# A change to a kernel

A Trainium2 kernel in Tile for eight cores. Each change is traced through the code before it is run; then its result is given, and at the end why.

## The inputs

From the reference program:

~~~python
kernel_name = 'mk_hybrid_d1_jaxref_r8_1bcb6a'
~~~

The reference program's inputs, by name, type and shape, before any split over the cores:

~~~text
L0_attn_a_hidden_states: bfloat16 [4, 512, 256]
L0_attn_a_Wq: bfloat16 [256, 256]
L0_attn_a_bq: bfloat16 [256]
L0_attn_a_Wk: bfloat16 [256, 256]
L0_attn_a_bk: bfloat16 [256]
L0_attn_a_Wv: bfloat16 [256, 256]
L0_attn_a_bv: bfloat16 [256]
L0_attn_a_Wo: bfloat16 [256, 256]
L0_attn_a_bo: bfloat16 [256]
L0_attn_a_latent_keys: bfloat16 [64, 256]
L0_attn_b_Wq: bfloat16 [256, 256]
L0_attn_b_Wk: bfloat16 [256, 256]
L0_attn_b_Wv: bfloat16 [256, 256]
L0_attn_b_Wo: bfloat16 [256, 256]
L0_attn_b_Wg1: bfloat16 [8, 256]
L0_attn_b_Wg2: bfloat16 [256, 8]
L0_attn_b_o_norm_weight: bfloat16 [8]
L0_ffn_Wsh_up: bfloat16 [2, 256, 128]
L0_ffn_Wsh_down: bfloat16 [2, 128, 256]
L0_ffn_Wrt_up: bfloat16 [16, 256, 128]
L0_ffn_Wrt_down: bfloat16 [16, 128, 256]
L0_ffn_W_router: bfloat16 [256, 16]
~~~

## The kernel

This version passes the check below. Lines that stand in the diff are not repeated here, as marked.

~~~python
import math
import numpy as np
import ml_dtypes
import concourse.bass as bass
from concourse import mybir
from concourse.replica_groups import get_cc_xor_peer_info
F32 = mybir.dt.float32
BF16 = mybir.dt.bfloat16
F16 = mybir.dt.float16
ALU = mybir.AluOpType
ACTF = mybir.ActivationFunctionType
AX = mybir.AxisListType
BIG = 1e30
MASK16 = 60000.0
N_EXP = 16
PTW = 768
OFF_A, OFF_B = 64, 576
Q_LO = (0, 64, 128, 192)
def input_shard_spec():
    return {"L0_attn_a_hidden_states": (("core_a", "core_b"), None, None)}
def _parity_tables():
    inv = 1.0 / 10000.0 ** (np.arange(0, 8, 2, dtype=np.float32) / np.float32(8))
    out = np.zeros((2, 128, 128), np.float32)
    r = np.arange(128)
    for p in range(2):
        for t in range(2):
            chunk = 2 * (4 * t + r // 32) + p
            pos = (chunk * 32 + r % 32).astype(np.float32)
            f = pos[:, None] * inv[None, :].astype(np.float32)
            c, s = np.cos(f), np.sin(f)
            sc = np.float32(1.0 / math.sqrt(8))
            out[p, :, 32 + t * 8:32 + t * 8 + 8] = np.concatenate([c, c], 1) * sc
            out[p, :, 48 + t * 8:48 + t * 8 + 8] = np.concatenate([-s, s], 1) * sc
            for n in range(16):
                b, w = n // 4, n % 4
                kc = 2 * (2 * b + w % 2) + (p if w < 2 else 1 - p)
                out[p, :, t * 16 + n] = np.where(kc == chunk, BIG, np.where(kc > chunk, -BIG, 0.0))
        for b in range(4):
            w = r // 32
            kc = 2 * (2 * b + w % 2) + np.where(w < 2, p, 1 - p)
            pos = (kc * 32 + r % 32).astype(np.float32)
            f = pos[:, None] * inv[None, :].astype(np.float32)
            c, s = np.cos(f), np.sin(f)
            out[p, :, 64 + b * 8:64 + b * 8 + 8] = np.concatenate([c, c], 1)
            out[p, :, 96 + b * 8:96 + b * 8 + 8] = np.concatenate([-s, s], 1)
    return out
def _const_tables():
    r = np.arange(128)
    ident = np.eye(128, dtype=np.float32)
    tri = np.where(np.arange(64)[None, :] >= (r % 64)[:, None], 3.0e38, 0.0)
    ind = (r[:, None] // 32 == np.arange(4)[None, :]) / 32.0
    m8 = (r[:, None] // 16 == np.arange(8)[None, :]) * 1.0
    m16 = (r[:, None] // 8 == np.arange(16)[None, :]) * 1.0
    kc = np.zeros((128, 4, 24), np.float32)
    for b in range(4):
        kc[r, b, 4 * b + r // 32] = -MASK16
        kc[:, b, 16] = 256.0
    e0 = np.zeros((128, 128), np.float32)
    e0[0] = 1.0
    rsc = np.where((r % 32 >= 8) & (r % 32 < 24), MASK16, 1.0).astype(np.float32)[:, None]
    t16 = np.concatenate([ident, ind, kc.reshape(128, 96), e0], 1).astype(np.float16)
    tb = np.concatenate([ident, tri, m8, m16], 1).astype(ml_dtypes.bfloat16)
    return t16, tb, rsc
def kernel(tc, ins, outs):
    from contextlib import ExitStack
    nc = tc.nc
    with ExitStack() as es:
        _body(tc, nc, ins, outs[0], es)
def _body(tc, nc, ins, out, es):
    V, S, G, T = nc.vector, nc.scalar, nc.gpsimd, nc.tensor
    W = {k.replace("L0_", ""): v for k, v in ins.items()}
    cpool = es.enter_context(tc.sbuf_pool(name="const", bufs=1))
    wpool = es.enter_context(tc.sbuf_pool(name="work", bufs=2))
    spool = es.enter_context(tc.sbuf_pool(name="small", bufs=4))
    mpool = es.enter_context(tc.sbuf_pool(name="mid", bufs=4))
    psum = es.enter_context(tc.psum_pool(name="psum", bufs=6))
    pacc = es.enter_context(tc.psum_pool(name="pacc", bufs=1))
    def ct(shape, dt=BF16, name=None):
# ... lines 79 to 88 stand in the diff
    for t in range(2):
        nc.sync.dma_start(
# ... lines 91 to 109 stand in the diff
    e0 = t16[:, 228:356]
    def load2(name, eng):
# ... lines 112 to 137 stand in the diff
    wo_b = load2("attn_b_Wo", nc.sync)
    wg1 = ct([8, 256], name="wg1")
# ... lines 140 to 168 stand in the diff
    latT = ct([128, 2, 64], name="latT")
    V.tensor_copy(out=latT[:], in_=pt[:])
    latbd = ct([128, 2, 8, 64], name="latbd")
    for j in range(2):
        V.tensor_tensor(
            out=latbd[:, j],
            in0=latT[:, j].unsqueeze(1).to_broadcast([128, 8, 64]),
# ... lines 176 to 204 stand in the diff
            T.matmul(
                pb[:, u],
                lhsT=latbd[:, j, (kt % 4) * 2:(kt % 4) * 2 + 2, :],
                rhs=woTa[:, j],
                start=True, stop=True,
# ... lines 210 to 368 stand in the diff
        inc0 = bin(peer.peer_dma_mask).count("1")
        cc.remote_dma(
            xpar[:].rearrange("p k t -> p (k t)"), xown[:].rearrange("p k t -> p (k t)"),
# ... lines 372 to 378 stand in the diff
    def rope(pq, dst, cmp, ctl, stl):
        a = wpool.tile([128, 32, 8], F32, name="ra")
        b = wpool.tile([128, 32, 8], F32, name="rb")
        V.tensor_tensor(out=a[:], in0=pq, in1=ctl.unsqueeze(1).to_broadcast([128, 32, 8]), op=ALU.mult)
        V.tensor_tensor(out=b[:, :, 0:4], in0=pq[:, :, 4:8], in1=stl[:, 0:4].unsqueeze(1).to_broadcast([128, 32, 4]), op=ALU.mult)
# ... lines 384 to 403 stand in the diff
            T.matmul(pkv[:], lhsT=xkv[:, k, b], rhs=wkv[:, k], start=(k == 0), stop=(k == 1))
        rope(
            pkv[:, 0:256].rearrange("p (h d) -> p h d", d=8), Kt[:, b, :, 0:8], kc[:, b].rearrange("p (h d) -> p h d", d=8),
            ptab[:, 64 + 8 * b:72 + 8 * b], ptab[:, 96 + 8 * b:104 + 8 * b],
        )
# ... lines 409 to 524 stand in the diff
~~~

## The check

Each version is built for the chip and then run in the instruction-level simulator with its race detector on. The run must end, and the outputs must be finite and agree with the reference within bounds. A version can fail by a data race, a semaphore race, a deadlock, NaN or inf, wrong values, a read of memory that it has not written, or a refusal by the build. The simulator fills memory that was never written with NaN and refuses most reads of bytes that still belong to an earlier tile. Tile gives a tile its slot at its first write; tiles of one tag take their slots in the order in which the code first writes them, while other ready work may be reordered; a deadlock over slots is found when the kernel is built.

## Change 1, to the kernel above

~~~diff
--- before.py
+++ after.py
@@ -79,10 +79,14 @@
         return cpool.tile(shape, dt, name=name)
     def ps(shape, dt=F32, name="ps"):
         return psum.tile(shape, dt, tag="ps", name=name)
+    prep_n = [0]
+    def ps2(shape, dt=F32, name="psp"):
+        prep_n[0] ^= 1
+        return pacc.tile(shape, dt, tag=f"acc{prep_n[0]}", name=name)
     xown = ct([128, 2, 256], F16, name="xown")
     xpar = ct([128, 2, 256], F16, name="xpar")
     xkv = ct([128, 2, 4, 2, 64], F16, name="xkv")
-    gath = ct([128, 8, 2, 256], name="gath")
+    gath = ct([128, 2, 8, 256], name="gath")
     par = nc.sync.snap(nc.sync.partition_id() % 2)
     xin = ct([128, 2, 256], name="xin")
     xsrc = W["attn_a_hidden_states"][0].rearrange("(t i q s) d -> q t i s d", t=2, i=4, q=2, s=32)
@@ -91,19 +95,16 @@
             out=xin[:, t, :],
             in_=xsrc[bass.ds(par, 1), t].rearrange("q i s d -> (q i) s d"),
         )
-    ptab_d = nc.inline_tensor(_parity_tables(), name="parity_tables")
-    ptab = ct([128, 128], F32, name="ptab")
-    nc.sync.dma_start(out=ptab[:], in_=ptab_d[bass.ds(par, 1)].rearrange("q p f -> (q p) f"))
     t16_np, tb_np, rsc_np = _const_tables()
     tb_d = nc.inline_tensor(tb_np, name="const_bf16")
     t16_d = nc.inline_tensor(t16_np, name="const_f16")
     rsc_d = nc.inline_tensor(rsc_np, name="const_f32")
+    ptab_d = nc.inline_tensor(_parity_tables(), name="parity_tables")
     tb = ct([128, tb_np.shape[1]], name="tb")
-    nc.scalar.dma_start(out=tb[:], in_=tb_d[:])
     t16 = ct([128, t16_np.shape[1]], F16, name="t16")
-    nc.scalar.dma_start(out=t16[:], in_=t16_d[:])
     rsc = ct([128, 1], F32, name="rsc")
-    nc.scalar.dma_start(out=rsc[:], in_=rsc_d[:])
+    ptab = ct([128, 128], F32, name="ptab")
+    lat = ct([64, 256], name="lat")
     ident, tri, m8, m16 = tb[:, 0:128], tb[:, 128:192], tb[:, 192:200], tb[:, 200:216]
     ident16, ind = t16[:, 0:128], t16[:, 128:132]
     kconst = t16[:, 132:228].rearrange("p (b c) -> p b c", b=4)
@@ -112,26 +113,23 @@
         t = ct([128, 2, 256], name="w_" + name)
         eng.dma_start(out=t[:], in_=W[name].rearrange("(t p) f -> p t f", p=128))
         return t
-    lat = ct([64, 256], name="lat")
+    nc.scalar.dma_start(out=tb[:], in_=tb_d[:])
     nc.scalar.dma_start(out=lat[:], in_=W["attn_a_latent_keys"][:, :])
     wq_a = load2("attn_a_Wq", nc.scalar)
+    nc.scalar.dma_start(out=t16[:], in_=t16_d[:])
+    bqv = ct([128, 2, 2], name="bqv")
+    nc.scalar.dma_start(out=bqv[:, 0, :], in_=W["attn_a_bq"].rearrange("(t p) -> p t", p=128))
     wo_a = load2("attn_a_Wo", nc.scalar)
     wv_a = load2("attn_a_Wv", nc.scalar)
-    bqv = ct([128, 2, 2], name="bqv")
-    nc.scalar.dma_start(out=bqv[:, 0, :], in_=W["attn_a_bq"].rearrange("(t p) -> p t", p=128))
-    nc.scalar.dma_start(out=bqv[:, 1, :], in_=W["attn_a_bv"].rearrange("(t p) -> p t", p=128))
+    nc.sync.dma_start(out=bqv[:, 1, :], in_=W["attn_a_bv"].rearrange("(t p) -> p t", p=128))
     bo = ct([1, 256], name="bo")
-    nc.scalar.dma_start(out=bo[:], in_=W["attn_a_bo"].rearrange("(o f) -> o f", o=1))
+    nc.sync.dma_start(out=bo[:], in_=W["attn_a_bo"].rearrange("(o f) -> o f", o=1))
     wr = ct([128, 2, 16], name="wr")
     nc.sync.dma_start(out=wr[:], in_=W["ffn_W_router"].rearrange("(p k) e -> p k e", k=2))
     wup = ct([128, 18, 2, 128], name="wup")
     wdn = ct([128, 18, 256], name="wdn")
     nc.sync.dma_start(out=wup[:, 0:2], in_=W["ffn_Wsh_up"].rearrange("e (p k) d -> p e k d", k=2))
     nc.sync.dma_start(out=wdn[:, 0:2], in_=W["ffn_Wsh_down"].rearrange("e p h -> p e h"))
-    for q in range(2):
-        sl = slice(8 * q, 8 * q + 8)
-        nc.sync.dma_start(out=wup[:, 2 + 8 * q:10 + 8 * q], in_=W["ffn_Wrt_up"][sl].rearrange("e (p k) d -> p e k d", k=2))
-        nc.sync.dma_start(out=wdn[:, 2 + 8 * q:10 + 8 * q], in_=W["ffn_Wrt_down"][sl].rearrange("e p h -> p e h"))
     wq_b = load2("attn_b_Wq", nc.sync)
     wk_b = load2("attn_b_Wk", nc.sync)
     wv_b = load2("attn_b_Wv", nc.sync)
@@ -140,29 +138,49 @@
     nc.sync.dma_start(out=wg1[:], in_=W["attn_b_Wg1"][:, :])
     wg2 = ct([128, 2, 8], name="wg2")
     nc.sync.dma_start(out=wg2[:], in_=W["attn_b_Wg2"].rearrange("(t p) r -> p t r", p=128))
+    for q in range(2):
+        sl = slice(8 * q, 8 * q + 8)
+        nc.sync.dma_start(out=wup[:, 2 + 8 * q:10 + 8 * q], in_=W["ffn_Wrt_up"][sl].rearrange("e (p k) d -> p e k d", k=2))
+        nc.sync.dma_start(out=wdn[:, 2 + 8 * q:10 + 8 * q], in_=W["ffn_Wrt_down"][sl].rearrange("e p h -> p e h"))
+    nc.sync.dma_start(out=rsc[:], in_=rsc_d[:])
+    nc.sync.dma_start(out=ptab[:], in_=ptab_d[bass.ds(par, 1)].rearrange("q p f -> (q p) f"))
     onorm = ct([128, 8], name="onorm")
     nc.sync.dma_start(out=onorm[:], in_=W["attn_b_o_norm_weight"][:].partition_broadcast(128))
-    mhalf = ct([128, 32], F32, name="mhalf")
-    G.memset(mhalf[:], -0.5)
-    G.memset(gath[:], 0.0)
-    sel = ct([128, 16, 128], F16, name="sel")
-    G.tensor_copy(out=sel[:], in_=ident16[:, 0:16].unsqueeze(2).to_broadcast([128, 16, 128]))
+    cc = es.enter_context(tc.collective(replica_groups=[list(range(8))], shared_outs=[xpar[:], gath[:]], sems=3))
+    mhalf = ct([128, 1], F32, name="mhalf")
+    V.memset(mhalf[:], -0.5)
     rows = ct([128, 1280], F16, name="rows")
-    G.memset(rows[:], 0.0)
+    V.memset(rows[:], 0.0)
     gpad = ct([128, 2, 128], F16, name="gpad")
-    G.memset(gpad[:], 0.0)
+    V.memset(gpad[:], 0.0)
     Qt = ct([128, 2, 32, 32], F16, name="Qt")
-    G.memset(Qt[:], 0.0)
-    Kt = ct([128, 4, 32, 32], F16, name="Kt")
-    for b in range(4):
-        G.tensor_copy(out=Kt[:, b, :, 8:32], in_=kconst[:, b].unsqueeze(1).to_broadcast([128, 32, 24]))
+    V.memset(Qt[:], 0.0)
+    PT = ct([128, 32, PTW], name="PT")
+    V.memset(PT[:, :, 0:64], 0.0)
+    V.memset(PT[:, :, 512:576], 0.0)
     Vt = ct([128, 4, 32, 9], name="Vt")
-    G.memset(Vt[:, :, :, 8:9], 1.0)
-    PT = ct([128, 32, PTW], name="PT")
-    G.memset(PT[:, :, 0:64], 0.0)
-    G.memset(PT[:, :, 512:576], 0.0)
+    V.memset(Vt[:, :, :, 8:9], 1.0)
     def kslice(ap, k):
         return ap.rearrange("p (c k) -> p k c", k=2)[:, k]
+    def ln_tile(src, t, dsts):
+        st = spool.tile([128, 6], F32, name="st")
+        mv = spool.tile([128, 2], F32, name="mv")
+        V.bn_stats(out=st[:], in_=src[:, t])
+        V.bn_aggr(out=mv[:], in_=st[:])
+        rs = spool.tile([128, 1], F32, name="rs")
+        V.tensor_scalar(out=rs[:], in0=mv[:, 1:2], scalar1=1e-5, scalar2=None, op0=ALU.add)
+        G.tensor_tensor(out=rs[:], in0=rs[:], in1=mhalf[:], op=ALU.pow)
+        xn = wpool.tile([128, 256], F16, name="xn")
+        V.tensor_scalar(
+            out=xn[:], in0=src[:, t], scalar1=mv[:, 0:1], scalar2=rs[:], op0=ALU.subtract, op1=ALU.mult
+        )
+        px = ps([128, 2, 128], F16)
+        for k in range(2):
+            T.transpose(px[:, k], kslice(xn[:], k), ident16)
+        for eng, dst in dsts(px):
+            (S.copy if eng == "S" else V.tensor_copy)(out=dst[0], in_=dst[1])
+    def tcols(t):
+        return slice(t * 128, (t + 1) * 128)
     pt = ps([128, 2, 64], BF16)
     for j in range(2):
         T.transpose(pt[:, j], lat[:, j * 128:(j + 1) * 128], ident[0:64, 0:64])
@@ -176,29 +194,33 @@
             in1=m8.unsqueeze(2).to_broadcast([128, 8, 64]),
             op=ALU.mult,
         )
+    x1 = ct([128, 2, 256], F32, name="x1")
+    xnT = ct([128, 2, 256], F16, name="xnT1")
+    for t in range(2):
+        ln_tile(xin, t, lambda px: [("V", (xnT[:, :, tcols(t)], px[:]))])
     amat = ct([128, 2, 1024], F16, name="amat")
-    for k in range(2):
-        for j in range(2):
+    for j in range(2):
+        for k in range(2):
             pa = ps([128, 512])
             T.matmul(pa[:], lhsT=kslice(wq_a[:, j], k), rhs=latbd[:, j], start=True, stop=True)
             S.activation(amat[:, k, j * 512:(j + 1) * 512], pa[:], ACTF.Copy, scale=0.25)
     for j in range(2):
         pc = ps([1, 512])
         T.matmul(pc[:], lhsT=bqv[:, 0, j:j + 1], rhs=latbd[:, j], start=True, stop=True)
-        V.tensor_scalar(out=rows[0:1, j * 512:(j + 1) * 512], in0=pc[:], scalar1=0.25, scalar2=None, op0=ALU.mult)
-    def transpose_w(w, name, strided):
-        pw = ps([128, 2, 256], BF16)
+        S.activation(rows[0:1, j * 512:(j + 1) * 512], pc[:], ACTF.Copy, scale=0.25)
+    def transpose_w(w, strided):
+        pw = ps2([128, 2, 256], BF16)
         for a in range(2):
             for o in range(2):
                 src = kslice(w[:, o], a) if strided else w[:, o, a * 128:(a + 1) * 128]
                 T.transpose(pw[:, a, o * 128:(o + 1) * 128], src, ident)
         return pw
-    pw = transpose_w(wo_a, "woTa", False)
+    pw = transpose_w(wo_a, False)
     woTa = ct([128, 2, 256], name="woTa")
-    V.tensor_copy(out=woTa[:], in_=pw[:])
+    S.copy(out=woTa[:], in_=pw[:])
     bmat = ct([128, 8, 256], F16, name="bmat")
     for kk in range(4):
-        pb = ps([128, 2, 256])
+        pb = ps2([128, 2, 256])
         for u in range(2):
             kt = 2 * kk + u
             j = kt // 4
@@ -210,159 +232,152 @@
             )
         S.copy(out=bmat[:, 2 * kk:2 * kk + 2], in_=pb[:])
     cmat = ct([128, 2, 256], F16, name="cmat")
-    pcm = ps([128, 2, 256])
+    pcm = ps2([128, 2, 256])
     for k in range(2):
         for j in range(2):
             T.matmul(pcm[:, k], lhsT=kslice(wv_a[:, j], k), rhs=woTa[:, j], start=(j == 0), stop=(j == 1))
-    V.tensor_copy(out=cmat[:], in_=pcm[:])
-    pbr = ps([1, 256])
+    S.copy(out=cmat[:], in_=pcm[:])
+    pbr = ps2([1, 256])
     for j in range(2):
         T.matmul(pbr[:], lhsT=bqv[:, 1, j:j + 1], rhs=woTa[:, j], start=(j == 0), stop=(j == 1))
     V.tensor_tensor(out=rows[0:1, 1024:1280], in0=pbr[:], in1=bo[:], op=ALU.add)
-    def layernorm_T(src, dst):
-        st = spool.tile([128, 2, 6], F32, name="st")
-        mv = spool.tile([128, 2, 2], F32, name="mv")
-        for t in range(2):
-            V.bn_stats(out=st[:, t], in_=src[:, t])
-            V.bn_aggr(out=mv[:, t], in_=st[:, t])
-        ve = spool.tile([128, 2], F32, name="ve")
-        rs = spool.tile([128, 2], F32, name="rs")
-        V.tensor_scalar(out=ve[:], in0=mv[:, :, 1], scalar1=1e-5, scalar2=None, op0=ALU.add)
-        G.tensor_tensor(out=rs[:], in0=ve[:], in1=mhalf[:, 0:2], op=ALU.pow)
-        xn = wpool.tile([128, 2, 256], F16, name="xn")
-        for t in range(2):
-            V.tensor_scalar(
-                out=xn[:, t], in0=src[:, t], scalar1=mv[:, t, 0:1], scalar2=rs[:, t:t + 1],
-                op0=ALU.subtract, op1=ALU.mult,
-            )
-        px = ps([128, 2, 256], F16)
-        for t in range(2):
-            for k in range(2):
-                T.transpose(px[:, k, t * 128:(t + 1) * 128], kslice(xn[:, t], k), ident16)
-        V.tensor_copy(out=dst, in_=px[:])
-    x1 = ct([128, 2, 256], F32, name="x1")
-    xnT = ct([128, 2, 256], F16, name="xnT1")
-    layernorm_T(xin, xnT[:])
-    for t in range(2):
-        tsl = slice(t * 128, (t + 1) * 128)
-        w01 = wpool.tile([128, 16, 64], F16, name="w01")
-        ex = wpool.tile([128, 16, 64], F16, name="ex")
-        v8 = spool.tile([128, 16, 8], F32, name="v8")
-        d4 = spool.tile([128, 16, 4], F32, name="d4")
-        e4 = spool.tile([128, 16, 4], F32, name="e4")
-        s4 = spool.tile([128, 16], F32, name="s4")
-        nmx = spool.tile([128, 16], F32, name="nmx")
-        pls = []
-        for hh in range(2):
-            pl = ps([128, 8, 64])
-            pls.append(pl)
-            for k in range(2):
-                T.matmul(pl[:], lhsT=xnT[:, k, tsl], rhs=amat[:, k, hh * 512:(hh + 1) * 512], start=(k == 0), stop=False)
-            T.matmul(pl[:], lhsT=e0, rhs=rows[:, hh * 512:(hh + 1) * 512], start=False, stop=True)
-            for h in range(8):
-                V.max(out=v8[:, hh * 8 + h], in_=pl[:, h])
-            hsl = slice(hh * 8, hh * 8 + 8)
-            V.tensor_scalar(out=nmx[:, hsl], in0=v8[:, hsl, 0], scalar1=-1.0, scalar2=None, op0=ALU.mult)
-            for h in range(8):
-                S.activation(ex[:, hh * 8 + h], pl[:, h], ACTF.Exp, bias=nmx[:, hh * 8 + h:hh * 8 + h + 1])
-            V.tensor_tensor(
-                out=w01[:, hsl], in0=pl[:], in1=v8[:, hsl, 3:4].to_broadcast([128, 8, 64]), op=ALU.is_ge
-            )
-        V.tensor_tensor(
-            out=d4[:], in0=v8[:, :, 0:4], in1=nmx[:].unsqueeze(2).to_broadcast([128, 16, 4]), op=ALU.add
-        )
-        S.activation(e4[:], d4[:], ACTF.Exp)
-        V.tensor_reduce(out=s4[:], in_=e4[:], axis=AX.X, op=ALU.add)
-        V.reciprocal(out=s4[:], in_=s4[:])
-        G.tensor_tensor(out=ex[:], in0=ex[:], in1=s4[:].unsqueeze(2).to_broadcast([128, 16, 64]), op=ALU.mult)
-        V.tensor_tensor(out=ex[:], in0=ex[:], in1=w01[:], op=ALU.mult)
+    w01 = [ct([128, 16, 64], F16, name=f"w01_{t}") for t in range(2)]
+    exs = [ct([128, 16, 64], F16, name=f"ex_{t}") for t in range(2)]
+    v8 = ct([128, 2, 16, 8], F32, name="v8")
+    units = [(t, hh) for t in range(2) for hh in range(2)]
+    pls = {}
+    for t, hh in units:
+        pl = ps([128, 8, 64])
+        pls[t, hh] = pl
+        for k in range(2):
+            T.matmul(pl[:], lhsT=xnT[:, k, tcols(t)], rhs=amat[:, k, hh * 512:(hh + 1) * 512], start=(k == 0), stop=False)
+        T.matmul(pl[:], lhsT=e0, rhs=rows[:, hh * 512:(hh + 1) * 512], start=False, stop=True)
+    for t, hh in units:
+        pl = pls[t, hh]
+        hsl = slice(hh * 8, hh * 8 + 8)
+        for h in range(8):
+            V.max(out=v8[:, t, hh * 8 + h], in_=pl[:, h])
+        vv = v8[:, t, hsl]
+        d4 = spool.tile([128, 8, 4], F32, name="d4")
+        s4 = spool.tile([128, 8], F32, name="s4")
+        nb = spool.tile([128, 8], F32, name="nb")
+        V.tensor_tensor(out=d4[:], in0=vv[:, :, 0:4], in1=vv[:, :, 0:1].to_broadcast([128, 8, 4]), op=ALU.subtract)
+        S.activation(d4[:], d4[:], ACTF.Exp)
+        V.tensor_reduce(out=s4[:], in_=d4[:], axis=AX.X, op=ALU.add)
+        S.activation(s4[:], s4[:], ACTF.Ln)
+        V.scalar_tensor_tensor(out=nb[:], in0=s4[:], scalar=-1.0, in1=vv[:, :, 0], op0=ALU.mult, op1=ALU.subtract)
+        V.tensor_tensor(out=w01[t][:, hsl], in0=pl[:], in1=vv[:, :, 3:4].to_broadcast([128, 8, 64]), op=ALU.is_ge)
+        for h in range(8):
+            S.activation(exs[t][:, hh * 8 + h], pl[:, h], ACTF.Exp, bias=nb[:, h:h + 1])
+        V.tensor_tensor(out=exs[t][:, hsl], in0=exs[t][:, hsl], in1=w01[t][:, hsl], op=ALU.mult)
+    for t in range(2):
         wT = wpool.tile([128, 8, 128], F16, name="wT")
         for q in range(2):
             pq = ps([128, 4, 128], F16)
             for u in range(4):
-                T.transpose(pq[:, u], ex[:, (4 * q + u) * 2:(4 * q + u) * 2 + 2, :], ident16)
+                T.transpose(pq[:, u], exs[t][:, (4 * q + u) * 2:(4 * q + u) * 2 + 2, :], ident16)
             if q == 0:
                 S.copy(out=wT[:, 0:4], in_=pq[:])
             else:
                 V.tensor_copy(out=wT[:, 4:8], in_=pq[:])
         po = ps([128, 256])
         for k in range(2):
-            T.matmul(po[:], lhsT=xnT[:, k, tsl], rhs=cmat[:, k], start=(k == 0), stop=False)
+            T.matmul(po[:], lhsT=xnT[:, k, tcols(t)], rhs=cmat[:, k], start=(k == 0), stop=False)
         T.matmul(po[:], lhsT=e0, rhs=rows[:, 1024:1280], start=False, stop=False)
         for kt in range(8):
             T.matmul(po[:], lhsT=wT[:, kt], rhs=bmat[:, kt], start=False, stop=(kt == 7))
         V.tensor_tensor(out=x1[:, t], in0=po[:], in1=xin[:, t], op=ALU.add)
+    sel = ct([128, 16, 128], F16, name="sel")
+    G.tensor_copy(out=sel[:], in_=ident16[:, 0:16].unsqueeze(2).to_broadcast([128, 16, 128]))
     wqg = ct([128, 2, 512], name="wqg")
     wkv = ct([128, 2, 512], name="wkv")
-    for w, dst, nm in ((wq_b, wqg[:, :, 0:256], "q"), (wk_b, wkv[:, :, 0:256], "k"), (wv_b, wkv[:, :, 256:512], "v")):
-        pw = transpose_w(w, nm, True)
-        V.tensor_copy(out=dst, in_=pw[:])
-    pw = transpose_w(wo_b, "o", False)
+    for w, dst in ((wq_b, wqg[:, :, 0:256]), (wk_b, wkv[:, :, 0:256]), (wv_b, wkv[:, :, 256:512])):
+        pw = transpose_w(w, True)
+        S.copy(out=dst, in_=pw[:])
+    pw = transpose_w(wo_b, False)
     woTb = ct([128, 2, 256], name="woTb")
-    V.tensor_copy(out=woTb[:], in_=pw[:])
-    pg = ps([8, 256], BF16)
+    S.copy(out=woTb[:], in_=pw[:])
+    pg = ps2([8, 256], BF16)
     for o in range(2):
         T.transpose(pg[:, o * 128:(o + 1) * 128], wg2[:, o], ident)
     wg2T = ct([8, 256], name="wg2T")
-    V.tensor_copy(out=wg2T[:], in_=pg[:])
-    pg2 = ps([128, 2, 256])
+    S.copy(out=wg2T[:], in_=pg[:])
+    pg2 = ps2([128, 2, 256])
     for k in range(2):
         T.matmul(pg2[:, k], lhsT=kslice(wg1[:], k), rhs=wg2T[:], start=True, stop=True)
-    V.tensor_copy(out=wqg[:, :, 256:512], in_=pg2[:])
+    S.copy(out=wqg[:, :, 256:512], in_=pg2[:])
     def ffn(src, emit):
         xT = wpool.tile([128, 2, 256], F16, name="xT")
-        layernorm_T(src, xT[:])
-        pr = ps([128, 2, 16])
-        for t in range(2):
-            for k in range(2):
-                T.matmul(pr[:, t], lhsT=xT[:, k, t * 128:(t + 1) * 128], rhs=wr[:, k], start=(k == 0), stop=(k == 1))
+        pr = None
         r8 = spool.tile([128, 2, 8], F32, name="r8")
         rn = spool.tile([128, 2], F32, name="rn")
         rsum = spool.tile([128, 2], F32, name="rsum")
         re = spool.tile([128, 2, 16], F32, name="re")
+        pg = None
+        gT = wpool.tile([128, 256], F16, name="gT")
         for t in range(2):
-            V.max(out=r8[:, t], in_=pr[:, t])
-        V.tensor_scalar(out=rn[:], in0=r8[:, :, 0], scalar1=-1.0, scalar2=None, op0=ALU.mult)
-        for t in range(2):
-            S.activation(re[:, t], pr[:, t], ACTF.Exp, bias=rn[:, t:t + 1], accum_out=rsum[:, t:t + 1])
-        V.reciprocal(out=rsum[:], in_=rsum[:])
-        for t in range(2):
+            ln_tile(src, t, lambda px: [("V", (xT[:, :, tcols(t)], px[:]))])
+            pr = ps([128, 16])
+            for k in range(2):
+                T.matmul(pr[:], lhsT=xT[:, k, tcols(t)], rhs=wr[:, k], start=(k == 0), stop=(k == 1))
+            V.max(out=r8[:, t], in_=pr[:])
+            V.tensor_scalar(out=rn[:, t:t + 1], in0=r8[:, t, 0:1], scalar1=-1.0, scalar2=None, op0=ALU.mult)
+            S.activation(re[:, t], pr[:], ACTF.Exp, bias=rn[:, t:t + 1], accum_out=rsum[:, t:t + 1])
+            V.reciprocal(out=rsum[:, t:t + 1], in_=rsum[:, t:t + 1])
             V.scalar_tensor_tensor(
-                out=re[:, t], in0=pr[:, t], scalar=r8[:, t, 1:2], in1=re[:, t], op0=ALU.is_ge, op1=ALU.mult
+                out=re[:, t], in0=pr[:], scalar=r8[:, t, 1:2], in1=re[:, t], op0=ALU.is_ge, op1=ALU.mult
             )
             V.tensor_scalar(out=gpad[:, t, 0:16], in0=re[:, t], scalar1=rsum[:, t:t + 1], scalar2=None, op0=ALU.mult)
-        pg = ps([128, 256], F16)
-        for t in range(2):
-            T.transpose(pg[:, t * 128:(t + 1) * 128], gpad[:, t], ident16)
-        gT = wpool.tile([128, 256], F16, name="gT")
-        V.tensor_copy(out=gT[:], in_=pg[:])
+            pg = ps([128, 128], F16)
+            T.transpose(pg[:], gpad[:, t], ident16)
+            V.tensor_copy(out=gT[:, tcols(t)], in_=pg[:])
         acc = [pacc.tile([128, 256], F32, tag=f"acc{t}", name=f"acc{t}") for t in range(2)]
-        for pr_i in range(9):
+        mids = [None] * 9
+        pus = [None] * 9
+        def up(i):
             pu = ps([128, 2, 256])
             for u in range(2):
-                e = 2 * pr_i + u
                 for k in range(2):
-                    T.matmul(pu[:, u], lhsT=wup[:, e, k], rhs=xT[:, k], start=(k == 0), stop=(k == 1))
+                    T.matmul(pu[:, u], lhsT=wup[:, 2 * i + u, k], rhs=xT[:, k], start=(k == 0), stop=(k == 1))
             mid = mpool.tile([128, 2, 256], BF16, name="mid")
             S.activation(mid[:], pu[:], ACTF.Gelu)
-            if pr_i > 0:
-                pb = ps([128, 2, 256])
-                for u in range(2):
-                    T.matmul(pb[:, u], lhsT=sel[:, 2 * pr_i + u - 2], rhs=gT[:], start=True, stop=True)
-                mid2 = mpool.tile([128, 2, 256], BF16, name="mid2")
-                V.tensor_tensor(out=mid2[:], in0=mid[:], in1=pb[:], op=ALU.mult)
-                mid = mid2
+            mids[i] = mid
+        def gate(i):
+            pb = ps([128, 2, 256])
             for u in range(2):
-                e = 2 * pr_i + u
-                for t in range(2):
-                    T.matmul(acc[t][:], lhsT=mid[:, u, t * 128:(t + 1) * 128], rhs=wdn[:, e], start=(e == 0), stop=(e == 17))
-        for t in range(2):
-            emit(t, acc[t])
+                T.matmul(pb[:, u], lhsT=sel[:, 2 * i + u - 2], rhs=gT[:], start=True, stop=True)
+            mid2 = cpool.tile([128, 2, 256], BF16, tag=f"mid2_{i}", name=f"mid2_{i}")
+            V.tensor_tensor(out=mid2[:], in0=mids[i][:], in1=pb[:], op=ALU.mult)
+            mids[i] = mid2
+        def down(i, t):
+            for u in range(2):
+                e = 2 * i + u
+                T.matmul(acc[t][:], lhsT=mids[i][:, u, tcols(t)], rhs=wdn[:, e], start=(e == 0), stop=(e == 17))
+        up(0)
+        up(1)
+        down(0, 0)
+        for i in range(2, 9):
+            up(i)
+            gate(i - 1)
+            if i > 2:
+                down(i - 2, 0)
+        gate(8)
+        down(7, 0)
+        down(8, 0)
+        emit(0, acc[0])
+        for i in range(9):
+            down(i, 1)
+        emit(1, acc[1])
     x2 = ct([128, 2, 256], F32, name="x2")
     ffn(x1, lambda t, a: V.tensor_tensor(out=x2[:, t], in0=a[:], in1=x1[:, t], op=ALU.add))
-    layernorm_T(x2, xown[:])
-    G.tensor_copy(out=xkv[:, :, :, 0], in_=xown[:].rearrange("p k (b s) -> p k b s", b=4))
-    cc = es.enter_context(tc.collective(replica_groups=[list(range(8))], shared_outs=[xpar[:], gath[:]], sems=3))
+    Kt = ct([128, 4, 32, 32], F16, name="Kt")
+    for b in range(4):
+        G.tensor_copy(out=Kt[:, b, :, 8:32], in_=kconst[:, b].unsqueeze(1).to_broadcast([128, 32, 24]))
+    for t in range(2):
+        ln_tile(x2, t, lambda px: [
+            ("V", (xown[:, :, tcols(t)], px[:])),
+            ("S", (xkv[:, :, 2 * t:2 * t + 2, 0], px[:].rearrange("p k (b s) -> p k b s", b=2))),
+        ])
     inc0 = 16
     for arm in tc.SwitchCoreId([mybir.EngineType.Pool], n=256):
         peer = get_cc_xor_peer_info(arm.logical, 1, node_id_4=arm.node_id_4)
@@ -372,7 +387,6 @@
             remote_sem=cc.sems[0], pid=peer.peer_pid, routing_id=peer.peer_routing_id, dma_engine_mask=peer.peer_dma_mask,
         )
     cc.wait_inc(cc.sems[0], inc0, acquire=[xpar[:]])
-    V.tensor_copy(out=xkv[:, :, :, 1], in_=xpar[:].rearrange("p k (b s) -> p k b s", b=4))
     qc = ct([128, 2, 256], F16, name="qc")
     kc = ct([128, 4, 256], F16, name="kc")
     sig = ct([128, 2, 256], F32, name="sig")
@@ -384,20 +398,24 @@
         V.tensor_tensor(out=b[:, :, 4:8], in0=pq[:, :, 0:4], in1=stl[:, 4:8].unsqueeze(1).to_broadcast([128, 32, 4]), op=ALU.mult)
         V.tensor_tensor(out=cmp, in0=a[:], in1=b[:], op=ALU.add)
         G.tensor_copy(out=dst, in_=cmp)
+    pqc = None
+    qTc = ct([128, 2, 256], F16, name="qTc")
     for t in range(2):
         pqg = ps([128, 512])
         for k in range(2):
-            T.matmul(pqg[:], lhsT=xown[:, k, t * 128:(t + 1) * 128], rhs=wqg[:, k], start=(k == 0), stop=(k == 1))
+            T.matmul(pqg[:], lhsT=xown[:, k, tcols(t)], rhs=wqg[:, k], start=(k == 0), stop=(k == 1))
         rope(
             pqg[:, 0:256].rearrange("p (h d) -> p h d", d=8), Qt[:, t, :, 0:8], qc[:, t].rearrange("p (h d) -> p h d", d=8),
             ptab[:, 32 + 8 * t:40 + 8 * t], ptab[:, 48 + 8 * t:56 + 8 * t],
         )
-        S.activation(sig[:, t], pqg[:, 256:512], ACTF.Tanh, scale=0.5)
-        V.scalar_tensor_tensor(
-            out=sig[:, t].rearrange("p (h d) -> p h d", d=8), in0=sig[:, t].rearrange("p (h d) -> p h d", d=8),
-            scalar=1.0, in1=onorm[:].unsqueeze(1).to_broadcast([128, 32, 8]), op0=ALU.add, op1=ALU.mult,
-        )
-    pkm = ps([128, 2, 16])
+        S.activation(sig[:, t], pqg[:, 256:512], ACTF.Exp, scale=-1.0)
+        pqc = ps([128, 2, 128], F16)
+        for f in range(2):
+            T.transpose(pqc[:, f], qc[:, t, 128 * f:128 * f + 128], ident16)
+        S.copy(out=qTc[:, :, tcols(t)], in_=pqc[:])
+    V.tensor_copy(out=xkv[:, :, :, 1], in_=xpar[:].rearrange("p k (b s) -> p k b s", b=4))
+    kbd = ct([128, 2, 16, 16], F16, name="kbd")
+    pkm = pacc.tile([128, 2, 16], F32, tag="acc0", name="pkm")
     for b in range(4):
         pkv = ps([128, 512])
         for k in range(2):
@@ -409,116 +427,138 @@
         S.copy(out=Vt[:, b, :, 0:8], in_=pkv[:, 256:512].rearrange("p (h d) -> p h d", d=8))
         for f in range(2):
             T.matmul(pkm[:, f, 4 * b:4 * b + 4], lhsT=kc[:, b, 128 * f:128 * f + 128], rhs=ind, start=True, stop=True)
-    kbd = ct([128, 2, 16, 16], F16, name="kbd")
     for f in range(2):
         V.tensor_tensor(
             out=kbd[:, f], in0=pkm[:, f].unsqueeze(1).to_broadcast([128, 16, 16]),
             in1=m16.unsqueeze(2).to_broadcast([128, 16, 16]), op=ALU.mult,
         )
-    pqc = ps([128, 2, 256], F16)
-    for t in range(2):
-        for f in range(2):
-            T.transpose(pqc[:, f, t * 128:(t + 1) * 128], qc[:, t, 128 * f:128 * f + 128], ident16)
-    qTc = ct([128, 2, 256], F16, name="qTc")
-    S.copy(out=qTc[:], in_=pqc[:])
-    gts = []
-    for t in range(2):
-        pgt = ps([128, 32, 16])
-        for f in range(2):
-            T.matmul(pgt[:, 16 * f:16 * f + 16], lhsT=qTc[:, f, t * 128:(t + 1) * 128], rhs=kbd[:, f], start=True, stop=True)
-        gt = ct([128, 32, 16], F32, name=f"gt{t}")
-        V.tensor_tensor(
-            out=gt[:], in0=pgt[:], in1=ptab[:, 16 * t:16 * t + 16].unsqueeze(1).to_broadcast([128, 32, 16]), op=ALU.add
-        )
-        gts.append(gt)
-    po = [pacc.tile([128, 32, 9], F32, tag=f"acc{t}", name=f"po{t}") for t in range(2)]
+    V.tensor_scalar(out=sig[:], in0=sig[:], scalar1=1.0, scalar2=None, op0=ALU.add)
+    V.reciprocal(out=sig[:], in_=sig[:])
+    G.tensor_tensor(
+        out=sig[:].rearrange("p t (h d) -> p (t h) d", d=8), in0=sig[:].rearrange("p t (h d) -> p (t h) d", d=8),
+        in1=onorm[:].unsqueeze(1).to_broadcast([128, 64, 8]), op=ALU.mult,
+    )
     KT = ct([128, 8, 512], F16, name="KT")
     QT = ct([128, 8, 256], F16, name="QT")
-    for g in range(8):
+    g8 = ct([128, 2, 32, 8], F32, name="g8")
+    thr = ct([128, 2, 32], F32, name="thr")
+    pgts = []
+    gts = []
+    for f in range(2):
+        hf = slice(16 * f, 16 * f + 16)
+        for t in range(2):
+            pgt = ps([128, 16, 16])
+            T.matmul(pgt[:], lhsT=qTc[:, f, tcols(t)], rhs=kbd[:, f], start=True, stop=True)
+            gt = wpool.tile([128, 16, 16], F32, name="gt")
+            V.tensor_tensor(
+                out=gt[:], in0=pgt[:], in1=ptab[:, 16 * t:16 * t + 16].unsqueeze(1).to_broadcast([128, 16, 16]), op=ALU.add
+            )
+            for h in range(16):
+                V.max(out=g8[:, t, 16 * f + h], in_=gt[:, h])
+            V.tensor_scalar(out=thr[:, t, hf], in0=g8[:, t, hf, 3], scalar1=-1e29, scalar2=None, op0=ALU.max)
+            V.tensor_tensor(
+                out=Qt[:, t, hf, 8:24], in0=gt[:], in1=thr[:, t, hf].unsqueeze(2).to_broadcast([128, 16, 16]), op=ALU.is_lt
+            )
+    po = [pacc.tile([128, 32, 9], F32, tag=f"acc{t}", name=f"po{t}") for t in range(2)]
+    def qk(g):
+        hs = slice(4 * g, 4 * g + 4)
         pk = ps([128, 512], F16)
         for b in range(4):
-            T.transpose(pk[:, b * 128:(b + 1) * 128], Kt[:, b, 4 * g:4 * g + 4, :], ident16)
-        V.tensor_copy(out=KT[:, g], in_=pk[:])
-    g8 = ct([128, 2, 32, 8], F32, name="g8")
-    fin = ct([128, 2, 256], F16, name="fin")
-    for g in range(8):
-        hs = slice(4 * g, 4 * g + 4)
-        for t in range(2):
-            for h in range(4 * g, 4 * g + 4):
-                V.max(out=g8[:, t, h], in_=gts[t][:, h])
-            thr = spool.tile([128, 4], F32, name="thr")
-            V.tensor_scalar(out=thr[:], in0=g8[:, t, hs, 3], scalar1=-1e29, scalar2=None, op0=ALU.max)
-            V.tensor_tensor(
-                out=Qt[:, t, hs, 8:24], in0=gts[t][:, hs], in1=thr[:].unsqueeze(2).to_broadcast([128, 4, 16]), op=ALU.is_lt
-            )
+            T.transpose(pk[:, b * 128:(b + 1) * 128], Kt[:, b, hs, :], ident16)
+        (S.copy if g < 2 else V.tensor_copy)(out=KT[:, g], in_=pk[:])
         pq = ps([128, 256], F16)
         for t in range(2):
-            T.transpose(pq[:, t * 128:(t + 1) * 128], Qt[:, t, hs, :], ident16)
+            T.transpose(pq[:, tcols(t)], Qt[:, t, hs, :], ident16)
         V.tensor_scalar(out=QT[:, g], in0=pq[:], scalar1=rsc[:], scalar2=None, op0=ALU.mult)
-        for j in range(4):
-            h = 4 * g + j
-            r = slice(32 * j, 32 * j + 32)
-            sa = ps([128, 448])
-            T.matmul(sa[:, 0:192], lhsT=KT[r, g, 128:256], rhs=QT[r, g, 64:256], start=True, stop=True)
-            T.matmul(sa[:, 192:448], lhsT=KT[r, g, 0:128], rhs=QT[r, g, 0:256], start=True, stop=True)
-            S.activation(PT[:, h, 64:512], sa[:], ACTF.Exp)
-            sb = ps([128, 192])
-            T.matmul(sb[:, 0:64], lhsT=KT[r, g, 384:512], rhs=QT[r, g, 192:256], start=True, stop=True)
-            T.matmul(sb[:, 64:192], lhsT=KT[r, g, 256:384], rhs=QT[r, g, 128:256], start=True, stop=True)
-            S.activation(PT[:, h, 576:768], sb[:], ACTF.Exp)
-            for o in (64, 256, 576, 640):
-                V.tensor_tensor(
-                    out=PT[0:64, h, o:o + 64], in0=PT[0:64, h, o:o + 64], in1=tri[0:64], op=ALU.min
-                )
+    def scores(p):
+        g = p // 2
+        h0 = 2 * p
+        rr = [slice(32 * ((h0 + u) % 4), 32 * ((h0 + u) % 4) + 32) for u in range(2)]
+        sa = [ps([128, 448], name=f"sa{u}") for u in range(2)]
+        sb = ps([128, 2, 192], name="sb")
+        for u in range(2):
+            T.matmul(sa[u][:, 192:448], lhsT=KT[rr[u], g, 0:128], rhs=QT[rr[u], g, 0:256], start=True, stop=True)
+        for u in range(2):
+            T.matmul(sa[u][:, 0:192], lhsT=KT[rr[u], g, 128:256], rhs=QT[rr[u], g, 64:256], start=True, stop=True)
+        for u in range(2):
+            T.matmul(sb[:, u, 64:192], lhsT=KT[rr[u], g, 256:384], rhs=QT[rr[u], g, 128:256], start=True, stop=True)
+            T.matmul(sb[:, u, 0:64], lhsT=KT[rr[u], g, 384:512], rhs=QT[rr[u], g, 192:256], start=True, stop=True)
+        for u in range(2):
+            S.activation(PT[:, h0 + u, 64:512], sa[u][:], ACTF.Exp)
+        S.activation(PT[:, h0:h0 + 2, 576:768], sb[:], ACTF.Exp)
+        w1 = PT[0:64, h0:h0 + 2, 64:448].rearrange("p h (a c) -> p h a c", a=2)[:, :, :, 0:64]
+        w2 = PT[0:64, h0:h0 + 2, 576:704].rearrange("p h (a c) -> p h a c", a=2)
+        for w in (w1, w2):
+            V.tensor_tensor(
+                out=w, in0=w, in1=tri[0:64].unsqueeze(1).unsqueeze(1).to_broadcast([64, 2, 2, 64]), op=ALU.min
+            )
+    def pv(p):
+        for h in (2 * p, 2 * p + 1):
             for t, o, b, st, sp in (
                 (0, 0, 1, True, False), (0, 256, 0, False, True),
                 (1, 128, 1, True, False), (1, 384, 0, False, False), (1, 512, 3, False, False), (1, 640, 2, False, True),
             ):
                 T.matmul(po[t][:, h], lhsT=PT[:, h, o:o + 128], rhs=Vt[:, b, h], start=st, stop=sp)
+    fin = ct([128, 2, 256], F16, name="fin")
+    finT = ct([128, 2, 256], F16, name="finT")
+    def epilogue(f, t):
+        hf = slice(16 * f, 16 * f + 16)
+        fs = slice(128 * f, 128 * f + 128)
+        sq = wpool.tile([128, 16, 9], F32, name="sq")
+        S.activation(sq[:], po[t][:, hf], ACTF.Square)
+        ms = spool.tile([128, 16], F32, name="ms")
+        V.tensor_reduce(out=ms[:], in_=sq[:, :, 0:8], axis=AX.X, op=ALU.add)
+        V.scalar_tensor_tensor(out=ms[:], in0=sq[:, :, 8], scalar=8e-6, in1=ms[:], op0=ALU.mult, op1=ALU.add)
+        S.activation(ms[:], ms[:], ACTF.Ln, scale=0.125)
+        S.activation(ms[:], ms[:], ACTF.Exp, scale=-0.5)
+        on = wpool.tile([128, 16, 8], F32, name="on")
+        V.tensor_tensor(out=on[:], in0=po[t][:, hf, 0:8], in1=ms[:].unsqueeze(2).to_broadcast([128, 16, 8]), op=ALU.mult)
+        V.tensor_tensor(out=fin[:, t, fs], in0=on[:].rearrange("p h d -> p (h d)"), in1=sig[:, t, fs], op=ALU.mult)
+        pf = ps([128, 128], F16)
+        T.transpose(pf[:], fin[:, t, fs], ident16)
+        V.tensor_copy(out=finT[:, f, tcols(t)], in_=pf[:])
+    LAG = 2
+    qk(0)
+    for p in range(16):
+        scores(p)
+        if p % 2 == 0 and p < 14:
+            qk(p // 2 + 1)
+        if p >= LAG:
+            pv(p - LAG)
+        if p == 8 + LAG:
+            epilogue(0, 0)
+            epilogue(0, 1)
+    for p in range(16 - LAG, 16):
+        pv(p)
     x3 = ct([128, 2, 256], F32, name="x3")
-    finT = ct([128, 2, 256], F16, name="finT")
-    for t in range(2):
-        rsum = spool.tile([128, 32], F32, name="orsum")
-        V.reciprocal(out=rsum[:], in_=po[t][:, :, 8])
-        on = wpool.tile([128, 32, 8], F32, name="on")
-        V.tensor_tensor(out=on[:], in0=po[t][:, :, 0:8], in1=rsum[:].unsqueeze(2).to_broadcast([128, 32, 8]), op=ALU.mult)
-        sq = wpool.tile([128, 32, 8], F32, name="sq")
-        V.tensor_tensor(out=sq[:], in0=on[:], in1=on[:], op=ALU.mult)
-        ms = spool.tile([128, 32], F32, name="ms")
-        V.tensor_reduce(out=ms[:], in_=sq[:], axis=AX.X, op=ALU.add)
-        V.tensor_scalar(out=ms[:], in0=ms[:], scalar1=0.125, scalar2=1e-6, op0=ALU.mult, op1=ALU.add)
-        G.tensor_tensor(out=ms[:], in0=ms[:], in1=mhalf[:], op=ALU.pow)
-        V.tensor_tensor(out=on[:], in0=on[:], in1=ms[:].unsqueeze(2).to_broadcast([128, 32, 8]), op=ALU.mult)
-        V.scalar_tensor_tensor(
-            out=fin[:, t], in0=on[:].rearrange("p h d -> p (h d)"), scalar=0.5, in1=sig[:, t], op0=ALU.mult, op1=ALU.mult
-        )
-        pf = ps([128, 2, 128], F16)
-        for f in range(2):
-            T.transpose(pf[:, f], fin[:, t, f * 128:(f + 1) * 128], ident16)
-        S.copy(out=finT[:, :, t * 128:(t + 1) * 128], in_=pf[:])
+    for t in range(2):
+        epilogue(1, t)
         pw = ps([128, 256])
         for f in range(2):
-            T.matmul(pw[:], lhsT=finT[:, f, t * 128:(t + 1) * 128], rhs=woTb[:, f], start=(f == 0), stop=(f == 1))
+            T.matmul(pw[:], lhsT=finT[:, f, tcols(t)], rhs=woTb[:, f], start=(f == 0), stop=(f == 1))
         V.tensor_tensor(out=x3[:, t], in0=pw[:], in1=x2[:, t], op=ALU.add)
     x4 = ct([128, 2, 256], name="x4")
-    ffn(x3, lambda t, a: V.tensor_tensor(out=x4[:, t], in0=a[:], in1=x3[:, t], op=ALU.add))
-    for arm in tc.SwitchCoreId([mybir.EngineType.Pool], n=256):
-        me = arm.logical % 8
-        if me:
-            peer = get_cc_xor_peer_info(arm.logical, me, node_id_4=arm.node_id_4)
-            cc.remote_dma(
-                gath[:, me].rearrange("p t d -> p (t d)"), x4[:].rearrange("p t d -> p (t d)"),
-                remote_sem=cc.sems[1], pid=peer.peer_pid, routing_id=peer.peer_routing_id, dma_engine_mask=peer.peer_dma_mask,
-            )
-        else:
-            n = 0
-            for r in range(1, 8):
-                p = get_cc_xor_peer_info(arm.logical + r, r, node_id_4=arm.node_id_4)
-                n += bin(p.peer_dma_mask).count("1")
-            cc.wait_inc(cc.sems[1], n, acquire=[gath[:]])
+    G.memset(gath[:], 0.0)
+    def emit2(t, a):
+        V.tensor_tensor(out=x4[:, t], in0=a[:], in1=x3[:, t], op=ALU.add)
+        for arm in tc.SwitchCoreId([mybir.EngineType.Pool], n=256):
+            me = arm.logical % 8
+            if me:
+                peer = get_cc_xor_peer_info(arm.logical, me, node_id_4=arm.node_id_4)
+                cc.remote_dma(
+                    gath[:, t, me], x4[:, t],
+                    remote_sem=cc.sems[1 + t], pid=peer.peer_pid, routing_id=peer.peer_routing_id,
+                    dma_engine_mask=peer.peer_dma_mask,
+                )
+            else:
+                n = 0
+                for r in range(1, 8):
+                    p = get_cc_xor_peer_info(arm.logical + r, r, node_id_4=arm.node_id_4)
+                    n += bin(p.peer_dma_mask).count("1")
+                cc.wait_inc(cc.sems[1 + t], n, acquire=[gath[:, t]])
+    ffn(x3, emit2)
     ov = out.rearrange("b (t i q s) d -> b q t i s d", t=2, i=4, q=2, s=32)
     for t in range(2):
         nc.sync.dma_start(out=ov[0, 0, t], in_=x4[:, t])
-    for r in range(1, 8):
-        for t in range(2):
-            (nc.sync if r % 2 else nc.scalar).dma_start(out=ov[r // 2, r % 2, t], in_=gath[:, r, t])
+        for r in range(1, 8):
+            (nc.sync if r % 2 else nc.scalar).dma_start(out=ov[r // 2, r % 2, t], in_=gath[:, t, r])
~~~

### Trace

1. Hunks in order.
 - `ps2` is new. It alternates tags `acc1`/`acc0` in `pacc`. `gath` becomes `[128, 2, 8, 256]`.
 - Loads are reordered between the scalar and sync queues.
 - `tc.collective(...)` moves from after the second layernorm to the setup, and the early `G.memset(gath[:], 0.0)` goes.
 - `mhalf` shrinks to `[128, 1]`. Setup memsets move from G to V.
 - `ln_tile` replaces `layernorm_T`, one t at a time.
 - First attention: softmax through Ln, with four `pl` tiles live.
 - Weight preparation uses `ps2` and ScalarE copies.
 - `ffn` becomes `up`/`gate`/`down`, with `mid2_i` in `cpool`.
 - Second attention: `pkm` moves to `acc0`; gates are computed per half; `qk`, `scores`, `pv`, `epilogue` are new. `scores` handles two heads, and both share one `sb` tile.
 - `G.memset(gath[:], 0.0)` reappears after `x3`. The gather is split per t over `cc.sems[1 + t]`.

2. PSUM count: `psum` has 6 slots of one bank and `pacc` has two tags at bufs=1, so 8 of 8 banks. The `ps2` order is `wo_a` acc1, four `pb` acc0/acc1/acc0/acc1, `pcm` acc0, `pbr` acc1, then acc0, acc1, acc0, acc1, `pg` acc0, `pg2` acc1. Each is copied out before its tag recurs. `pkm` is read into `kbd` before `po0` is first written in `pv(0)`. No cycle here.

3. Slots of `mid` (bufs=4). Does `mids[0]`, held until `down(0, 1)`, block `up(4)`? `mids[1..]` are released by `gate(i)`, which replaces the list entry with `mid2`. At `up(4)`, `gate(1)` and `gate(2)` have read mids 1 and 2, so slots are free even with mid 0 held. At `up(8)`, the live mids are 0, 7 and 8. Strict rotation would not jam either: `down(0, 1)` needs only mid 0, `wdn` and the `acc1` bank, so it is ready work. `mid2_1..8` cost 8 × 1024 B and are reused by the second `ffn` after the first has read them.

4. Arithmetic. First attention: `nb = -ln(s) - max`, so `exp(l + nb)` is the old quotient. Gate: `Exp(scale=-1)`, +1, reciprocal, times `onorm` equals the old 0.5·(tanh(x/2)+1)·`onorm`. Epilogue: `sum(o²) + 8e-6·l²`, times 0.125, to the power -0.5, times o. With on = o/l this is on·(mean(on²)+1e-6)^-0.5, as before. Values agree.

5. `ln_tile` legality. G reads `rs` and `mhalf`, both `[128, 1]` in SBUF. `px` is a 512 B bank region read by V and, for `xkv`, by S; same-bank pairs of two engines are serialised. `xkv[:, :, 2 * t:2 * t + 2, 0]` is `[128, 2, 2, 64]`, matching `(b s)` with b=2. `xkv[:, :, :, 1]` is still written from `xpar` before `pkv`. This closes.

6. `pv` and `epilogue`. With LAG=2, at p=10 `pv(8)` has been issued, so heads 0..15 are in `po`; `epilogue(0, ·)` reads `hf` 0..15. Later `start=True` writes clear bits in the bank but not data. `pv` uses all 128 rows of `PT`, so it is one row tile.

7. `scores`, p=0: g=0, h0=0, `rr` = rows 0:32 and 32:64. At p=1: rows 64:96 and 96:128. At p=15: g=7, h0=30, rows 64:96 and 96:128. `sa` is two tiles, one bank per row tile (448 × 4 = 1792 B). `sb = ps([128, 2, 192], name="sb")` is 384 × 4 = 1536 B: one bank for both heads. The order is `sb[:, 0, 64:192]` and `sb[:, 0, 0:64]` from rows 0:32, then `sb[:, 1, 64:192]` and `sb[:, 1, 0:64]` from rows 32:64.
 Does anything order the second matmul of u=0 against the first of u=1? Both are TensorE instructions, on distinct row tiles, writing all 128 partitions of one bank. The Trainium skill's PSUM page says different row tiles cannot access one PSUM bank at the same time, that the ISA does not restrict it, and that software must synchronise them; such writes were measured to raise the collision error. Its TensorE page puts the start gap between matmuls on distinct row groups at about 4 ns, so a 128-column matmul overlaps its neighbour. Between two TensorE instructions Tile adds queue order only, and the printed lines put no wait there. The old code gave each head its own `sa` and `sb`, so each bank saw one row tile. The suspicion stands, on all 16 pairs.

8. The minima in `scores`: `w1` columns start at 64 and 256, `w2` at 576 and 640, the old four offsets. In0 and `tri[0:64]` both start at partition 0. Fine.

9. `gath`. Peers write `gath[:, t, me]` of core 0 by `cc.remote_dma`; core 0 waits `n` on `sems[1]` and then `sems[2]`, one semaphore per t, so increments do not mix. The memset on core 0 now follows the opening of the collective. Which signal tells cores 2..7 that it is over? The only exchange before it in the code is the xor-1 `xpar` one. So the printed lines show no order between core 0's clear and, say, core 5's write. Any ready signal inside the collective is unseen, so this is possible, not shown certain. Before, the memset preceded the opening.

10. Space: `PT` is 49,152 B. `wup`, `wdn`, `Kt`, `KT` and `gath` are 8–9 KiB each. The growth is about 8 KiB of `mid2_i` plus a few KiB of `w01`/`exs`, still below 208 KiB.

11. Weighing. Deadlock, space, values and unwritten reads closed. Two places remain, both unordered accesses: the shared `sb` bank written from two row tiles, present in every call of `scores` and met first, and the late `gath` clear against peers' writes. The forecast is a failure by a data race, with the bank conflict in `sb` the leading fault.

Verdict before the run: it fails with a data race (chance of passing: 27 in 100).

### Result

The version failed with a data race.

~~~text
concourse.bass_interp.WorkerRaceCondition: Worker process crashed during simulation: 1 (exit code 1), 2 (exit code 1), 7 (exit code 1), 8 (exit code 1)
Worker 1 raised bass_rust.PsumBankConflict: PSUM bank conflict (core 0): PE WRITE(sb_1180) and the earlier PE WRITE(sb_1180) both use PSUM bank 3, partitions 0-31, and nothing orders them: the earlier instruction is PE instruction #484 and engine PE is only synchronized with PE instructions through #472. PSUM collision: two Tensor Engine matmuls from different row tiles (stationary operands at SBUF partitions 0 and 32, tiling mode 32x128) write the same PSUM bank quadrant (partitions 0-127 and 0-127) without ordering. The PE array runs different row tiles of one tiling mode concurrently; on tr [cut]
Prior Instruction I-1186 :  PE Matmult out=[dt.float32@sb_1180_set:[[384, 128], [1, 64]]] in=[dt.float16@QT_1073_set+192:[[2048, 32], [1, 64]], dt.float16@KT_1072_set+384:[[4096, 32], [1, 128]]] start_tensor_calc=True stop_tensor_calc=True tile_size=(32, 128) tile_position=(0, 0) ldweights=False  layer=timed_kernel
Current Instruction I-1187 :  PE Matmult out=[dt.float32@sb_1180_set+256:[[384, 128], [1, 128]]] in=[dt.float16@QT_1073_set+65664:[[2048, 32], [1, 128]], dt.float16@KT_1072_set+131328:[[4096, 32], [1, 128]]] start_tensor_calc=True stop_tensor_calc=True tile_size=(32, 128) tile_position=(32, 0) ldweights=False  layer=timed_kernel
Prior Instruction Traceback:
File "kernel.py", line 68, in kernel
_body(tc, nc, ins, outs[0], es)
File "kernel.py", line 523, in _body
scores(p)
File "kernel.py", line 485, in scores
T.matmul(sb[:, u, 0:64], lhsT=KT[rr[u], g, 384:512], rhs=QT[rr[u], g, 192:256], start=True, stop=True)
~~~

## Trying a fix

Step 7 found this: the message's PE WRITE(sb_1180) pair, I-1186 at tile_position (0, 0) and I-1187 at (32, 0), meets in bank 3, with PE synchronised only through #472. Each head's row tile needs its own bank, as `sa` already has; no other printed tile shows this slip.

~~~diff
--- before.py
+++ after.py
@@ -476,5 +476,5 @@
         rr = [slice(32 * ((h0 + u) % 4), 32 * ((h0 + u) % 4) + 32) for u in range(2)]
         sa = [ps([128, 448], name=f"sa{u}") for u in range(2)]
-        sb = ps([128, 2, 192], name="sb")
+        sb = [ps([128, 192], name=f"sb{u}") for u in range(2)]
         for u in range(2):
             T.matmul(sa[u][:, 192:448], lhsT=KT[rr[u], g, 0:128], rhs=QT[rr[u], g, 0:256], start=True, stop=True)
@@ -482,9 +482,10 @@
             T.matmul(sa[u][:, 0:192], lhsT=KT[rr[u], g, 128:256], rhs=QT[rr[u], g, 64:256], start=True, stop=True)
         for u in range(2):
-            T.matmul(sb[:, u, 64:192], lhsT=KT[rr[u], g, 256:384], rhs=QT[rr[u], g, 128:256], start=True, stop=True)
-            T.matmul(sb[:, u, 0:64], lhsT=KT[rr[u], g, 384:512], rhs=QT[rr[u], g, 192:256], start=True, stop=True)
+            T.matmul(sb[u][:, 64:192], lhsT=KT[rr[u], g, 256:384], rhs=QT[rr[u], g, 128:256], start=True, stop=True)
+            T.matmul(sb[u][:, 0:64], lhsT=KT[rr[u], g, 384:512], rhs=QT[rr[u], g, 192:256], start=True, stop=True)
         for u in range(2):
             S.activation(PT[:, h0 + u, 64:512], sa[u][:], ACTF.Exp)
-        S.activation(PT[:, h0:h0 + 2, 576:768], sb[:], ACTF.Exp)
+        for u in range(2):
+            S.activation(PT[:, h0 + u, 576:768], sb[u][:], ACTF.Exp)
         w1 = PT[0:64, h0:h0 + 2, 64:448].rearrange("p h (a c) -> p h a c", a=2)[:, :, :, 0:64]
         w2 = PT[0:64, h0:h0 + 2, 576:704].rearrange("p h (a c) -> p h a c", a=2)
~~~

Each `sb` bank now receives two matmuls of one row tile, and its slot is reused only after the exponential has read it. A call of `scores` takes four of the six `psum` slots, each released by ScalarE alone, so no cycle arises and the values stay the same. The main risk is the late `gath` clear of step 9, which may race with peers' writes once the run gets that far. Chance of passing: 62 in 100.

The patched version failed with a data race.

~~~text
concourse.bass_interp.WorkerRaceCondition: Worker process crashed during simulation: 1 (exit code 1)
Worker 1 raised bass_rust.RaceCondition: Multi-core race on gath_115: prior op issued by core 0, current op issued by core 4 (detected on core 0)
WRITE(gath_115) without proper synchronization with prior op WRITE(gath_115) which is core 0 Pool instruction #5, but this WRITE is only synchronized with core 0 Pool instructions through #4.
Prior Instruction I-1790 :  PL Memset wait:S[DMAHOSTGEN0_88]>=16 out=[dt.bfloat16@gath_115_set:[[4096, 128], [1, 4096]]] mode=Const constant=0  layer=timed_kernel
[cut]
~~~

### A second try, on top of the first

The first fault is gone: no bank conflict in `sb` is reported, and a second fault that it hid now shows. Core 4's WRITE(gath_115) reaches core 0 ordered only through core 0's Pool #4, while the prior WRITE, I-1790, is Pool #5, a Memset: the `G.memset(gath[:], 0.0)` that the change put after `x3`. The rest of the message is cut. The collective opens during setup, and between it and the clear the printed code has only the exchange over `cc.sems[0]` with the xor-1 peer. The `gath` waits in `emit2` order core 0's own later accesses, not the clear. A repair has to put the clear before anything that lets a peer write. Placing it ahead of `tc.collective` does so, as in the passing version, for all seven senders and both halves.

~~~diff
--- before.py
+++ after.py
@@ -147,4 +147,5 @@
     onorm = ct([128, 8], name="onorm")
     nc.sync.dma_start(out=onorm[:], in_=W["attn_b_o_norm_weight"][:].partition_broadcast(128))
+    G.memset(gath[:], 0.0)
     cc = es.enter_context(tc.collective(replica_groups=[list(range(8))], shared_outs=[xpar[:], gath[:]], sems=3))
     mhalf = ct([128, 1], F32, name="mhalf")
@@ -540,5 +541,4 @@
         V.tensor_tensor(out=x3[:, t], in0=pw[:], in1=x2[:, t], op=ALU.add)
     x4 = ct([128, 2, 256], name="x4")
-    G.memset(gath[:], 0.0)
     def emit2(t, a):
         V.tensor_tensor(out=x4[:, t], in0=a[:], in1=x3[:, t], op=ALU.add)
~~~

The clear now precedes the opening of the collective, the order that the passing version had, and nothing local writes `gath` afterwards. `gath` has its own slot in `const`, so the space total is unchanged, and cores other than 0 still output zeros from it. The two halves keep separate semaphores and disjoint slices. What remains is a third fault behind these two, perhaps in the per-half sends or in values, since no run has ended yet. Chance of passing: 84 in 100.

The patched version passed the check.

The pass bears out both repairs, though the patched version was not run on a chip. The first patched run tried the split of `sb` alone and its bank conflict was gone; no run tested the moved clear without it. How opening the collective orders the earlier clear against the peers' writes is not in the printed lines; the pass shows only that it does. The patch cures both faults. It gives up the single exponential for two heads, takes four `psum` slots per call in place of three, and moves the late `gath` clear back to the setup. No other printed place needs mending.

## Why change 1 failed

The rule for `sb` comes from the Trainium skill's PSUM page: two row tiles may not write one bank × quadrant at the same time, and software must order them. One `sb` tile per head kept this before the change. The fault is real on a chip too: the page measured error 1004 for such writes at four or more columns per matmul, and these have 64 and 128.

The runs showed a second rule: a core's own write to bytes that peers also write must be ordered against their remote writes. `cc.wait_inc` does not do that for an earlier clear, since of this core's accesses to the buffers in `acquire=` it holds the later ones and not the earlier. Before the change, the clear stood ahead of the opening of the collective.

The trace in hindsight. Step 7 decided the first result, down to the pair: second matmul of u=0 against first of u=1. Step 9's doubt about the late `G.memset(gath[:], 0.0)` held: once `sb` was split, the run reported that clear against a peer's write, and the patched version, with the clear ahead of the opening, passed. Step 9 is loose where it says that core 0 "waits": `cc.wait_inc` executes nothing here and holds core 0's later accesses to `gath`. Step 10 is false on the growth: `w01` and `ex` took 2 × 2 × 2048 B in `wpool` before and take 4 × 2048 B in `cpool` now, so they add nothing, and `mid2` goes from 4 × 1024 B to 8 × 1024 B, which adds 4 KiB and not 8. Its conclusion that space suffices is not touched. Step 1 miscounts: the old collective stood after the third `layernorm_T` to run, `layernorm_T(x2, xown[:])`, not the second.

To carry over. When a change packs matmul outputs of several heads into one PSUM tile, check that the matmuls that write one bank × quadrant use one row tile, or that something beyond queue order separates them; disjoint columns do not protect different row tiles. When it moves the clear of a buffer that peers write, check that the clear still comes before whatever lets them write.
